# A change to a kernel

A Trainium2 kernel in raw Bass. Each change is traced through the code before it is run; then its result is given, and at the end why.

## The kernel

This version passes the check below. Parts that the changes do not touch are left out, as marked.

~~~python
import concourse.bass as bass
from concourse import mybir
from contextlib import ExitStack
F32 = mybir.dt.float32
BF16 = mybir.dt.bfloat16
U32 = mybir.dt.uint32
ALU = mybir.AluOpType
ACT = mybir.ActivationFunctionType
AX = mybir.AxisListType
P = 128
BATCH, SEQ, C = 4, 1024, 128
T = BATCH * SEQ
# ... lines 13 to 19 left out
class Chain:
    def __init__(self, eng, sem, base=0):
        self.eng, self.sem, self.base, self.n = eng, sem, base, 0
    def link(self, ins):
        self.n += 1
        ins.then_inc(self.sem, 1)
        self.eng.wait_ge(self.sem, self.base + self.n)
# ... lines 27 to 37 left out
    def sb(self, name, shape, dt=F32):
        return self.ctx.enter_context(self.nc.sbuf_tensor(f"{self.name}_{name}", shape, dt))
    def ps(self, name, shape=(P, 512), dt=F32):
        return self.ctx.enter_context(self.nc.psum_tensor(f"{self.name}_{name}", list(shape), dt))
    def sem(self, name):
        self.sems.append(self.nc.alloc_semaphore(f"{self.name}_{name}"))
        return self.sems[-1]
class Norm:
    def __init__(self, nc, s, X, XN, XT, ident, banks):
        self.nc, self.X, self.XN, self.XT, self.ident, self.banks = nc, X, XN, XT, ident, banks
# ... lines 48 to 52 left out
    def vector(self, dve):
# ... lines 54 to 61 left out
        v.tensor_tensor(dev[:], stats[:, :, 1], stats[:, :, 4], ALU.subtract).then_inc(self.chain, 1)
# ... lines 63 to 72 left out
        for i in range(NT):
            v.tensor_scalar(self.XN[:, i], self.X[:, i], mean[:, i:i + 1], self.rstd[:, i:i + 1], ALU.subtract, ALU.mult).then_inc(self.xn_ready, 1)
# ... lines 75 to 89 left out
def descending_rank(nc, c, rank, tmp, v, n):
    c.link(nc.vector.memset(rank[:], 0.0))
    for j in range(n):
        other = v[:, :, j:j + 1]
        if j:
            c.link(nc.vector.tensor_tensor(tmp[:, :, :j], other.to_broadcast([P, v.shape[1], j]), v[:, :, :j], ALU.is_gt))
            c.link(nc.vector.tensor_tensor(rank[:, :, :j], rank[:, :, :j], tmp[:, :, :j], ALU.add))
        if j < n - 1:
            m = n - 1 - j
            c.link(nc.vector.tensor_tensor(tmp[:, :, j + 1:], other.to_broadcast([P, v.shape[1], m]), v[:, :, j + 1:], ALU.is_ge))
            c.link(nc.vector.tensor_tensor(rank[:, :, j + 1:], rank[:, :, j + 1:], tmp[:, :, j + 1:], ALU.add))
def mixer_and_top2(nc, X, XN, XT, ident, x_dram, in_proj_w, A_log, B_mat, C_mat, out_proj_w, ln_w, ln_b, gate_w, gate_b, w1, b1, w2, b2):
    DI, DS = B_mat.shape
# ... lines 103 to 118 stand in the diff
    tr_use = {}
    def use_tr(*names):
        for name in names:
            tr_use[name] = len(tr_use)
# ... lines 123 to 132 left out
    wT_dram = nc.dram_tensor("top2_weights", [E, T], F32).ap()
    with Stage(nc, "mix") as s:
        wiT = s.sb("wiT", [P, 2 * CT * P])
        woT = s.sb("woT", [P, CT, C])
# ... lines 137 to 143 stand in the diff
        wi = q[:, 0:2 * CT * C // 2].rearrange("p (k c) a -> p k (c a)", k=2 * CT)
# ... lines 145 to 162 stand in the diff
        b1s = s.sb("b1s", [P, NH])
        w2s = s.sb("w2s", [P, NH, C])
        b2s = s.sb("b2s", [E, C])
        stats = s.sb("stats", [P, TPB, 6])
# ... lines 167 to 178 left out
        oT = s.sb("oT", [P, 2, GROUP])
        pj, po, ph = ([s.ps(f"{n}{k}") for k in range(2)] for n in ("pj", "po", "ph"))
        acc, tr = s.ps("acc"), s.ps("tr")
        w_in, c_in, w_mm, w_copied, exp_ready, pj_mm, pj_used, scanned, y_ready = (s.sem(n) for n in (
# ... lines 183 to 189 stand in the diff
            "logits_mm", "shifted", "ex_ready", "w_ready", "wt_mm", "wt_copied", "up_mm", "relu_done", "h_ready", "down_mm"))
        acc_mm, o_copied, moe_added = (s.sem(n) for n in ("acc_mm", "o_copied", "moe_added"))
        aff_in, istats_done, ivar_ready, istd_ready, ixn_ready, tr_mm, tr_free = (s.sem(n) for n in (
            "aff_in", "istats_done", "ivar_ready", "istd_ready", "ixn_ready", "tr_mm", "tr_free"))
# ... lines 194 to 196 left out
        with nc.Block() as block:
# ... lines 198 to 229 left out
            def _(pe):
# ... lines 231 to 327 left out
                for k in range(CT):
                    last = nc.tensor.transpose(pj[1][:, k * P:(k + 1) * P], wo[:, k * P:(k + 1) * P], ident[:])
                last.then_inc(w_mm, 1)
# ... lines 331 to 466 left out
            def _(pool):
# ... lines 468 to 477 left out
                    xt = X[:, n * TPG:(n + 1) * TPG]
                    nc.gpsimd.tensor_tensor(xt, xt, XN[:, n * TPG:(n + 1) * TPG], ALU.add).then_inc(moe_added, 1)
                def largest(b):
# ... lines 481 to 486 stand in the diff
                    for m in range(GPB * NH):
                        weigh(b * GPB * NH + m)
                        if m == REACH and b + 2 < BATCH:
# ... lines 490 to 494 left out
                add_out(NG - 1)
                pool.wait_ge(moe_added, NG)
            @block.vector
# ... lines 498 to 524 stand in the diff
                    dr, ct = divmod(k, CT)
                    src = xs[:, ct] if dr == 0 else xs[:, ct, ::-1]
                    c.link(nc.vector.tensor_tensor_scan(S[:, k, LEAD:], decay[:].to_broadcast([P, SEQ]), src, 0.0, ALU.mult, ALU.add))
                def reaches(b):
                    dve.sem_inc(scanned, 1)
                    c.link(redu(mx[:], S[:, :, LEAD:].rearrange("p k (c t) -> p k c t", t=CHUNK), AX.X, ALU.max, apply_absolute_value=True))
                    for dr in range(2):
                        last = tt(reach[:, dr * CT:(dr + 1) * CT], absB[:].unsqueeze(2).to_broadcast([P, CT, NCHUNK, DS]),
                                  mx[:, dr * CT:(dr + 1) * CT].unsqueeze(3).to_broadcast([P, CT, NCHUNK, DS]), ALU.mult)
# ... lines 534 to 558 stand in the diff
                        nc.vector.bn_stats(istats[:, t], X[:, b * TPB + t]).then_inc(istats_done, 1)
                    dve.wait_ge(istats_done, (b + 1) * TPB + 1)
                    c.link(tt(imean[:], istats[:, :, 1], istats[:, :, 4], ALU.add))
                    c.link(tt(idev[:], istats[:, :, 1], istats[:, :, 4], ALU.subtract))
# ... lines 563 to 566 left out
                    stt(ivar[:], ivar[:], 1.0 / C, idev[:], ALU.mult, ALU.add).then_inc(ivar_ready, 1)
                def normalise_in(b):
                    dve.wait_ge(istd_ready, b + 1)
                    c.link(nc.vector.reciprocal(irstd[:], idev[:]))
                    for t in range(TPB):
                        i = b * TPB + t
# ... lines 573 to 596 stand in the diff
                        else:
                            ins.then_inc(y_ready, 1)
                            dve.wait_ge(y_ready, b + 1)
                def add_mixed(b):
# ... lines 601 to 609 left out
                    c.link(tt(dev[:], stats[:, :, 1], stats[:, :, 4], ALU.subtract))
# ... lines 611 to 614 left out
                    stt(var[:], var[:], 1.0 / C, dev[:], ALU.mult, ALU.add).then_inc(var_ready, 1)
                def normalise(b):
                    dve.wait_ge(std_ready, b + 1)
                    c.link(nc.vector.reciprocal(rstd[:], dev[:]))
                    for t in range(TPB):
                        i = b * TPB + t
                        ts(XN[:, i], X[:, i], mean[:, t:t + 1], rstd[:, t:t + 1], ALU.subtract, ALU.mult).then_inc(xn_ready, 1)
                def route(b):
                    dve.wait_ge(logits_mm, b + 1)
                    c.link(tt(lg[:], po[0][:, 0:TPB * E].rearrange("p (t e) -> p t e", e=E), gb[:].unsqueeze(1).to_broadcast([P, TPB, E]), ALU.add))
                    c.link(redu(red[:], lg[:], AX.X, ALU.max))
                    tt(lg[:], lg[:], red[:].to_broadcast([P, TPB, E]), ALU.subtract).then_inc(shifted, 1)
                    dve.wait_ge(ex_ready, b + 1)
                    descending_rank(nc, c, rank, tmp, ex, E)
                    c.link(redu(red[:], ex[:], AX.X, ALU.add))
                    c.link(nc.vector.reciprocal(red[:], red[:]))
                    c.link(tt(ex[:], ex[:], red[:].to_broadcast([P, TPB, E]), ALU.mult))
                    stt(lg[:], rank[:], 1.5, ex[:], ALU.is_lt, ALU.mult).then_inc(w_ready, 1)
# ... lines 633 to 636 left out
                dve.wait_ge(c_in, 48)
                dve.wait_ge(exp_ready, 1)
                c.link(ts(al[:], al[:], -BOUND, -0.01, ALU.max, ALU.min))
                c.link(ts(decay[:], al[:, 0, 0:1], -1.0, None, ALU.mult))
# ... lines 641 to 649 stand in the diff
                c.link(ts(absB[:], B[:], -1.0, None, ALU.mult))
# ... lines 651 to 662 stand in the diff
                reaches(0)
                statistics_in(1)
                gains(0)
# ... lines 666 to 689 left out
def relu_attention(nc, X, XN, XT, ident, Wq, Wk, Wv):
# ... lines 691 to 697 left out
    with Stage(nc, "attn") as s:
# ... lines 699 to 702 left out
        mask = s.sb("mask", [P, GROUP])
# ... lines 704 to 721 left out
        with nc.Block() as block:
# ... lines 723 to 727 left out
            def _(pool):
                nc.gpsimd.memset(zeros[:], 0.0).then_inc(mask_made, 1)
                nc.gpsimd.memset(mask[:], 1.0 / SEQ).then_inc(mask_made, 1)
                pool.wait_ge(mask_made, 2)
                nc.gpsimd.affine_select(out=mask[:], in_=mask[:], compare_op=ALU.is_ge, fill=0.0, base=0,
# ... lines 733 to 735 left out
                with pool.Fori(0, BATCH) as b:
                    pool.wait_ge(head_done, b * H + 2)
                    nc.gpsimd.tensor_copy(xb[:], XT[:, bass.ds(b * SEQ, SEQ)]).then_inc(xb_ready, 1)
                    with pool.Fori(0, H // 2) as h2:
                        for par in range(2):
                            hh = b * H + h2 * 2 + par
                            pool.wait_ge(head_done, hh + 1)
                            nc.gpsimd.tensor_copy(wqk_f[:, par:par + 1], wqk[:, bass.ds(h2 * 2 + par, 1)]).then_inc(wqk_ready, 1)
            @block.tensor
            def _(pe):
                pe.wait_ge(w_in, 48)
                for h in range(H):
                    nc.tensor.matmul(sc[h // 4][:, (h % 4) * C:(h % 4 + 1) * C], wq[:, h], wk[:, h], start=True, stop=True)
                    last = nc.tensor.transpose(sc[2 + h // 4][:, (h % 4) * C:(h % 4 + 1) * C], wv[:, h], ident[:])
                last.then_inc(w_mm, 1)
# ... lines 751 to 754 left out
                pe.sem_inc(head_done, 2)
                with pe.Fori(0, BATCH) as b:
# ... lines 757 to 759 left out
                    for half in range(2):
                        nc.tensor.matmul(op[half][:], ident[:], XT[:, bass.ds(b * SEQ + half * GROUP, GROUP)], start=True, stop=False)
                    with pe.Fori(0, H // 2) as h2:
                        for par in range(2):
# ... lines 764 to 766 left out
                            for half in range(2):
                                nc.tensor.matmul(qp[half][:], wqk_f[:, par], XT[:, bass.ds(b * SEQ + half * GROUP, GROUP)],
                                                 start=True, stop=True).then_inc(q_mm, 1)
                            for m in range(KT):
                                ins = nc.tensor.matmul(sc[2 + m // TPG][:, (m % TPG) * C:(m % TPG + 1) * C], xb[:, m * P:(m + 1) * P],
                                                       wvT[:, bass.ds(h, 1), :].rearrange("p a c -> p (a c)"), start=True, stop=True)
# ... lines 773 to 804 left out
            def _(act):
# ... lines 806 to 811 left out
                with act.Fori(0, BATCH) as b:
                    with act.Fori(0, H // 2) as h2:
# ... lines 814 to 827 left out
            def _(dve):
# ... lines 829 to 833 left out
                dve.sem_inc(x_added, 1)
                with dve.Fori(0, BATCH) as b:
                    with dve.Fori(0, H // 2) as h2:
                        for par in range(2):
# ... lines 838 to 843 left out
                            for k, (_, _, _, w, on_diag) in enumerate(BLOCKS):
                                if on_diag:
                                    dve.wait_ge(s_mm, hh * NB + (k + 1))
                                    nc.vector.scalar_tensor_tensor(sim[:, par, k, 0:w], sc[k % SC][:, 0:w], 0.0, mask[:, 0:w],
# ... lines 848 to 850 left out
                    for half in range(2):
                        dve.wait_ge(t_mm, b * 2 + (half + 1))
                        xt = X[:, bass.ds(b * KT + half * TPG, TPG), :]
                        nc.vector.tensor_tensor(xt, sc[half][:].rearrange("p (t c) -> p t c", c=C), xt, ALU.add).then_inc(x_added, 1)
                dve.wait_ge(x_added, 2 * BATCH + 1)
def moe_grouped(nc, X, XN, XT, ident, router_w, bias, up_w, down_w, shared_up, shared_down):
    E, I = router_w.shape[0], up_w.shape[2]
    G, TOPG, K = 8, 4, 8
    EG = E // G
# ... lines 860 to 871 left out
    with Stage(nc, "grp") as s:
# ... lines 873 to 881 left out
        m1, m2, cnt, rank, tmp = (s.sb(n, [P, TPG, G]) for n in ("m1", "m2", "cnt", "rank", "tmp"))
        top = s.sb("top", [P, TPG, K])
        one = s.sb("one", [P, TPG, 1])
# ... lines 885 to 894 left out
        up_mm, relu_done, sq_done, h_done, down_mm, o_copied, tr_mm, x_added, ch = (s.sem(n) for n in (
# ... lines 896 to 899 left out
        with nc.Block() as block:
# ... lines 901 to 1033 left out
            def _(dve):
                c = Chain(dve, ch)
                tt, ts, stt, red = nc.vector.tensor_tensor, nc.vector.tensor_scalar, nc.vector.scalar_tensor_tensor, nc.vector.tensor_reduce
# ... lines 1037 to 1040 left out
                def rank_step(a, b):
                    for q in range(a, b):
                        other = m1[:, :, q:q + 1]
                        if q:
                            c.link(tt(tmp[:, :, :q], other.to_broadcast([P, TPG, q]), m1[:, :, :q], ALU.is_gt))
                            c.link(tt(rank[:, :, :q], rank[:, :, :q], tmp[:, :, :q], ALU.add))
                        if q < G - 1:
                            c.link(tt(tmp[:, :, q + 1:], other.to_broadcast([P, TPG, G - 1 - q]), m1[:, :, q + 1:], ALU.is_ge))
                            c.link(tt(rank[:, :, q + 1:], rank[:, :, q + 1:], tmp[:, :, q + 1:], ALU.add))
                def route_step(g, k):
                    sg_ = sg[:, g * TPG:(g + 1) * TPG]
                    thr = top[:, :, K - 1:K].to_broadcast([P, TPG, E])
                    if k == 0:
                        dve.wait_ge(sg_ready, g + 1)
                        c.link(tt(sfc[:], sg_, bs[:].unsqueeze(1).to_broadcast([P, TPG, E]), ALU.add))
                        c.link(red(flat(m1), grp(sfc), AX.X, ALU.max))
                    elif k == 1:
                        c.link(tt(grp(eq), grp(sfc), bcast(flat(m1), EG), ALU.is_equal))
# ... lines 1059 to 1073 left out
                    elif k == 9:
                        for i in range(TPG):
                            nc.vector.max(top[:, i], v2[:, i]).then_inc(ch, 1)
                        c.n += TPG
                        dve.wait_ge(ch, c.n)
# ... lines 1079 to 1094 left out
                    elif k == 13:
# ... lines 1096 to 1098 left out
                        dve.sem_inc(c_ready, 1)
# ... lines 1100 to 1128 left out
def selective_scan(nc, X, XN, XT, ident, in_proj_w, conv_w, conv_b, x_proj_w, A_log, D, out_proj_w):
    DI, TAPS = conv_w.shape[0], conv_w.shape[2]
    CT = DI // P
    N = A_log.shape[0]
    PAD = TAPS - 1
    L = 64
# ... lines 1135 to 1138 left out
    ROW = 1 + 2 * N
# ... lines 1140 to 1142 left out
    with Stage(nc, "ssm") as s:
# ... lines 1144 to 1156 left out
        after = s.sb("after", [P, P])
        ones = s.sb("ones", [P, P])
        halves = s.sb("halves", [P, TPB, HALF])
        steps = s.sb("steps", [P, 8])
# ... lines 1161 to 1188 left out
        G = s.sb("G", [P, 2, GROUP])
# ... lines 1190 to 1205 left out
        E_ready, EB_ready, bc_mm, G_ready, sum_mm, Mt_ready, y_mm, y_ready, out_mm, x_added, ch, ach = (s.sem(n) for n in (
# ... lines 1207 to 1211 left out
        with nc.Block() as block:
# ... lines 1213 to 1224 left out
            def _(pool):
# ... lines 1226 to 1230 left out
                nc.gpsimd.memset(steps[:], 1.0).then_inc(made, 1)
# ... lines 1232 to 1236 left out
                def keep(t, pattern, base, mult):
                    nc.gpsimd.affine_select(out=t, in_=t, compare_op=ALU.is_ge, fill=0.0, base=base, pattern=pattern, channel_multiplier=mult).then_inc(made, 1)
# ... lines 1239 to 1249 left out
                for part in range(3):
                    pool.wait_ge(made, 19 + 4 * part)
                    for h in range(HALF):
                        base = -(h * 4 * N + part * N)
                        nc.gpsimd.affine_select(out=selC[:, :, h * L:(h + 1) * L], in_=selC[:, :, h * L:(h + 1) * L], compare_op=ALU.not_equal, fill=1.0,
                                                base=base, pattern=[[-1, N], [0, L]], channel_multiplier=1).then_inc(made, 1)
                        nc.gpsimd.affine_select(out=selR[:, h], in_=selR[:, h], compare_op=ALU.not_equal, fill=1.0,
                                                base=base, pattern=[[0, P // N], [-1, N]], channel_multiplier=1).then_inc(made, 1)
# ... lines 1258 to 1265 left out
                def states(b):
                    for n in range(N):
# ... lines 1268 to 1271 left out
                        nc.gpsimd.tensor_tensor(EB[:, n % 2].rearrange("p (i t) -> p i t", t=L), E[:, n % 2].rearrange("p (i t) -> p i t", t=L),
                                                bcast(Bt[:, b % 2, :, n], L), ALU.mult).then_inc(EB_ready, 1)
# ... lines 1274 to 1280 left out
            def _(pe):
# ... lines 1282 to 1284 left out
                for k in range(CT):
                    nc.tensor.transpose(pj[1][:, k * P:(k + 1) * P], wo[:, k * P:(k + 1) * P], ident[:])
                    last = nc.tensor.transpose(sm[:, k * P:k * P + ROW], wx[:, k * P:(k + 1) * P], ident[0:ROW, 0:ROW])
                last.then_inc(w_mm, 1)
# ... lines 1289 to 1293 left out
                def project(b, n):
# ... lines 1295 to 1300 left out
                    at = b * SEQ + half * GROUP
                    nc.tensor.matmul(pj[n % 2][:], wiT[:, k * P:(k + 1) * P], XT[:, at:at + GROUP], start=True, stop=True).then_inc(pj_mm, 1)
                def front(b):
# ... lines 1304 to 1334 left out
                    nc.tensor.matmul(sm[:, TPB * ROW:TPB * ROW + TPB], after[:], delta[:, par], start=True, stop=True).then_inc(suf_mm, 1)
# ... lines 1336 to 1408 left out
                def states(b):
# ... lines 1410 to 1420 left out
                    for n in range(N):
                        pe.wait_ge(G_ready, b * N + n + 1)
                        nc.tensor.matmul(acc[:], ident[:], G[:, n % 2], start=(n == 0), stop=(n == N - 1)).then_inc(sum_mm, 1)
# ... lines 1424 to 1439 left out
            def _(act):
# ... lines 1441 to 1447 left out
                nc.scalar.activation(wxT[:], sm[:, 0:CT * P].rearrange("p (k c) -> p k c", c=P)[:, :, 0:ROW], ACT.Copy).then_inc(w_copied, 1)
# ... lines 1449 to 1529 left out
            def _(dve):
                c = Chain(dve, ch)
                tt, ts, stt = nc.vector.tensor_tensor, nc.vector.tensor_scalar, nc.vector.scalar_tensor_tensor
# ... lines 1533 to 1559 left out
                def front(b):
# ... lines 1561 to 1564 left out
                    stt(delta[:, par], raw[:, :, 0], 0.0, e1[:], ALU.max, ALU.add).then_inc(delta_ready, 1)
# ... lines 1566 to 1570 left out
                    stt(C3[:, par], b1[:], low2[:], q1[:], ALU.mult, ALU.add).then_inc(C_ready, 1)
# ... lines 1572 to 1574 left out
                    tt(wa[:], negA[:].unsqueeze(1).to_broadcast([P, TPB, N]), bcast(sm[:, TPB * ROW:TPB * ROW + TPB], N), ALU.mult).then_inc(wa_done, 1)
                    if b:
                        dve.wait_ge(Pd_ready, b)
                    for g in range(2):
                        dve.wait_ge(inc_mm, 2 * b + g + 1)
                        c0, m = g * CPG, CPG - g
                        total = (tp[0] if g == 0 else sm)[:].rearrange("p (c t) -> p c t", t=L)[:, 0:m, L - 1]
                        tt(pa[:, :, c0 + 1:c0 + 1 + m], bcast(negA[:], m), total.unsqueeze(1).to_broadcast([P, N, m]), ALU.mult).then_inc(pa_done, 1)
# ... lines 1583 to 1600 left out
                def states(b):
                    for n in range(N):
# ... lines 1603 to 1607 left out
                        tt(G[:, n % 2], cb[n % 2][:], EB[:, n % 2], ALU.mult).then_inc(G_ready, 1)
                        beside(b - 1, n)
                def mask(b):
# ... lines 1611 to 1613 left out
                    tt(Mt[:].rearrange("p i (h t) -> p i h t", h=HALF), acc[:].rearrange("p (i t) -> p i t", t=L).unsqueeze(2).to_broadcast([P, TPB, HALF, L]),
                       le[:].rearrange("p (h t) -> p h t", h=HALF).unsqueeze(1).to_broadcast([P, TPB, HALF, L]), ALU.mult).then_inc(Mt_ready, 1)
                def skip(b, k, g):
                    m = b * 4 + k * 2 + g
                    at = slice(g * GROUP, (g + 1) * GROUP)
                    dve.wait_ge(y_mm, m + 1)
                    stt(yt[:, k, at], xc[:, b, k, at], Ds[:, k:k + 1], tp[g][:], ALU.mult, ALU.add).then_inc(yt_half, 1)
# ... lines 1621 to 1651 left out
def capacity_route(nc, X, XN, XT, ident, router_w, idx, capacity, prefetch):
    E = router_w.shape[0]
    with Stage(nc, "route") as s:
# ... lines 1655 to 1660 left out
        before = s.sb("before", [P, P])
# ... lines 1662 to 1668 left out
        ahead_ready, cnt_mm, cnt_ready, cntT_mm, ch = (s.sem(n) for n in (
            "ahead_ready", "cnt_mm", "cnt_ready", "cntT_mm", "vector_chain"))
        norm = Norm(nc, s, X, XN, XT, ident, bank[2:4])
        with nc.Block() as block:
# ... lines 1673 to 1677 left out
            def _(pool):
                nc.gpsimd.memset(before[:], LEAST).then_inc(made, 1)
                nc.gpsimd.iota(number[:], pattern=[[P, NT]], base=(E - 1) * capacity, channel_multiplier=1).then_inc(made, 1)
                for e in range(E):
                    nc.gpsimd.memset(first[:, e:e + 1], float((e - 1) * capacity)).then_inc(made, 1)
# ... lines 1683 to 1734 left out
            def _(dve):
                c = Chain(dve, ch)
                tt, ts, stt, redu = nc.vector.tensor_tensor, nc.vector.tensor_scalar, nc.vector.scalar_tensor_tensor, nc.vector.tensor_reduce
# ... lines 1738 to 1741 left out
                tt(lg[:], lg[:], red[:].to_broadcast([P, NT, E]), ALU.subtract).then_inc(shifted, 1)
# ... lines 1743 to 1751 left out
                for i in range(NT):
# ... lines 1753 to 1759 left out
                    stt(ahead[:, i % 2, a:b], pb[:, a:b], p_i, before[:], ALU.subtract, ALU.is_lt).then_inc(ahead_ready, 1)
# ... lines 1761 to 1778 left out
def moe_capacity(nc, X, XN, XT, ident, idx, ys_dram, load_next, router_w, W1, b1, W2, b2):
    E, F = W1.shape[0], W1.shape[2]
    KT = F // P
    CAP, ROWS = capacity_rows(E)
# ... lines 1783 to 1789 left out
    with Stage(nc, "cap") as s:
# ... lines 1791 to 1810 left out
        with Stage(nc, "experts") as s1:
# ... lines 1812 to 1822 left out
            with nc.Block() as block:
                @block.gpsimd
                def _(pool):
                    pool.wait_ge(cleared, 16 * (E - 1))
                    for i in range(NT):
                        nc.gpsimd.indirect_dma_start(xs_dram, bass.IndirectOffsetOnAxis(ap=idx[:, i:i + 1], axis=0), XN[:, i], None).then_inc(sent, 16)
# ... lines 1829 to 1938 left out
def delta_rule(nc, X, XN, XT, ident, idx, ys_dram, routed_experts, W_qkvb, W_o, ln_g, ln_b, next_gate_w, gates):
    S = BATCH
    D_ = 64
    NH = W_o.shape[1] // D_
    JT = SEQ // P
# ... lines 1944 to 1958 left out
    ROWS = NORM + 2 * S
# ... lines 1960 to 1962 left out
    with Stage(nc, "delta") as s:
# ... lines 1964 to 1971 left out
        with Stage(nc, "wload") as s1:
# ... lines 1973 to 1978 left out
            w_in, w_mm, w_copied, wb_zero, x_added, stats_done, var_ready, std_ready, xn_ready, t_mm, xt_ready, ch = (s1.sem(n) for n in (
# ... lines 1980 to 1992 left out
            with nc.Block() as block:
# ... lines 1994 to 1998 left out
                def _(pool):
                    for i in range(NT):
                        nc.gpsimd.indirect_dma_start(XN[:, i], None, ys_dram, bass.IndirectOffsetOnAxis(ap=idx[:, i:i + 1], axis=0)).then_inc(back_in[i // TPG], 16)
# ... lines 2002 to 2009 left out
                def _(pe):
# ... lines 2011 to 2018 left out
                    for part in range(3):
                        for a in range(NCH):
                            last = nc.tensor.transpose(pw[part * 2 + a // 4][:, (a % 4) * P:(a % 4 + 1) * P], wn[:, part, a], ident[:])
                    last.then_inc(w_mm, 1)
# ... lines 2023 to 2033 left out
                def _(act):
# ... lines 2035 to 2041 left out
                    def weights(part):
                        for half in range(2):
# ... lines 2044 to 2047 left out
                            for sh in range(SHIFTS):
# ... lines 2049 to 2051 left out
                                last = nc.scalar.activation(dst[..., 0:D_ - sh], src[..., sh:], ACT.Copy)
                            last.then_inc(w_copied, 1)
# ... lines 2054 to 2071 left out
                def _(dve):
                    c = Chain(dve, ch)
                    tt, ts, stt = nc.vector.tensor_tensor, nc.vector.tensor_scalar, nc.vector.scalar_tensor_tensor
                    def statistics(g):
# ... lines 2076 to 2082 left out
                        tt(mean[:, own], stats[:, own, 1], stats[:, own, 4], ALU.add).then_inc(ch, 1)
                        tt(dev[:, own], stats[:, own, 1], stats[:, own, 4], ALU.subtract).then_inc(ch, 1)
                        tt(var[:, own], stats[:, own, 2], stats[:, own, 5], ALU.add).then_inc(ch, 1)
                        c.n += 3
                        dve.wait_ge(ch, c.n)
                        ts(mean[:, own], mean[:, own], 0.5, None, ALU.mult).then_inc(ch, 1)
                        stt(dev[:, own], dev[:, own], 0.25, dev[:, own], ALU.mult, ALU.mult).then_inc(ch, 1)
                        c.n += 2
                        dve.wait_ge(ch, c.n)
                        stt(var[:, own], var[:, own], 1.0 / C, dev[:, own], ALU.mult, ALU.add).then_inc(var_ready, 1)
# ... lines 2093 to 2107 left out
        with Stage(nc, "dots") as s1:
# ... lines 2109 to 2148 left out
            with nc.Block() as block:
                @block.gpsimd
                def _(pool):
                    pool.wait_ge(h_out, 16)
                    for I in range(NI):
                        for pos in made_by["pool"]:
# ... lines 2155 to 2158 left out
                            at = 0
# ... lines 2160 to 2246 left out
                def _(dve):
                    tt, stt = nc.vector.tensor_tensor, nc.vector.scalar_tensor_tensor
# ... lines 2249 to 2279 left out
        with Stage(nc, "alg") as s1:
# ... lines 2281 to 2290 left out
            b_mm, b_ready, ch, alpha_ready, alpha_mm = (s1.sem(n) for n in ("b_mm", "b_ready", "vector_chain", "alpha_ready", "alpha_mm"))
            with nc.Block() as block:
# ... lines 2293 to 2296 left out
                def _(pe):
                    for par in range(2):
                        for jj in range(JT // 2):
                            last = nc.tensor.matmul(pb[jj * Q32:(jj + 1) * Q32, :], wb2[:, par], XTj[:, :, 2 * jj + par], start=(par == 0), stop=(par == 1))
                    last.then_inc(b_mm, 1)
                    for (t, r), i in PAIRS.items():
                        pe.wait_ge(alpha_ready, i + 1)
                        last = nc.tensor.transpose(pa[i // 4][:, (i % 4) * P:(i % 4 + 1) * P], alphaT[:, i], ident[:])
# ... lines 2305 to 2384 left out
        with Stage(nc, "out") as s1:
# ... lines 2386 to 2394 left out
            total, away, spread, dev, rstd, shift = (s1.sb(n, [P, JT, S]) for n in ("total", "away", "spread", "dev", "rstd", "shift"))
# ... lines 2396 to 2409 left out
            with nc.Block() as block:
# ... lines 2411 to 2558 left out
                def _(dve):
# ... lines 2560 to 2566 left out
                    ts, stt = nc.vector.tensor_scalar, nc.vector.scalar_tensor_tensor
# ... lines 2568 to 2650 left out
def sinkhorn_gates(nc, ident, v, coef):
# ... lines 2652 to 2655 left out
    ROWS = BATCH * E
    EIGHT = 8
    OB = 4
    with Stage(nc, "sink") as s:
        ones = s.sb("ones", [P, P])
        vp = s.sb("vp", [P, TPB, BATCH, E])
        col = s.sb("col", [P, BATCH, E])
        row = s.sb("row", [P, NT])
        rowm = s.sb("rowm", [P, NT, 1])
        place = s.sb("place", [P, SEQ])
# ... lines 2666 to 2668 left out
        left = s.sb("left", [ROWS, 2, SEQ])
# ... lines 2670 to 2677 left out
        sp_, ct, rk = s.ps("sums"), s.ps("chosenT"), s.ps("rank")
        made, v_ready, sums_mm, vt_mm, left_ready, spot_ready, chosen_mm, hit_ready = (s.sem(n) for n in (
            "made", "v_ready", "sums_mm", "vt_mm", "left_ready", "spot_ready", "chosen_mm", "hit_ready"))
        rank_mm, best_ready, consts, vp_ready, ch = (s.sem(n) for n in ("rank_mm", "best_ready", "consts", "vp_ready", "vector_chain"))
        with nc.Block() as block:
# ... lines 2683 to 2714 left out
            def _(dve):
                c = Chain(dve, ch)
                tt, ts, stt, redu = nc.vector.tensor_tensor, nc.vector.tensor_scalar, nc.vector.scalar_tensor_tensor, nc.vector.tensor_reduce
# ... lines 2718 to 2736 left out
                for k in range(TAKEN // EIGHT):
                    top = best[:, k * EIGHT:(k + 1) * EIGHT]
# ... lines 2739 to 2773 left out
        out_mm, vec_added, part_ready, pool_added, ch, fold, x_out = (s.sem(n) for n in (
            "out_mm", "vec_added", "part_ready", "pool_added", "vector_chain", "fold", "x_out"))
# ... lines 2776 to 2836 left out
        X = s.sb("x", [P, NT, C])
# ... lines 2838 to 2885 left out
~~~

## The check

Each version is built for the chip and then run in the instruction-level simulator with its race detector on. The run must end, and the outputs must be finite and agree with the reference within bounds. A version can fail by a data race, a semaphore race, a deadlock, NaN or inf, wrong values, a read of memory that it has not written, or a refusal by the build. The simulator fills memory that was never written with NaN and refuses most reads of bytes that still belong to an earlier tile.

## Change 1, to the kernel above

~~~diff
--- before.py
+++ after.py
@@ -103,16 +103,21 @@
     CT = DI // P
     NSEG = 2 * CT
     BOUND = 10.0
-    QUAD = 4
+    QUAD, EIGHT, PARTY = 4, 8, 16
     E, H = w1.shape[0], w1.shape[2]
     HT = H // P
     NH = E * HT
     TPB = SEQ // P
     GPB = SEQ // GROUP
     HB, RB, CB = 5, 3, 6
-    LEAD, CHUNK = 32, 256
+    LEAD, CHUNK = 32, 128
     NCHUNK = SEQ // CHUNK
     WINDOW, ROW = LEAD + CHUNK, LEAD + SEQ
+    ENTRIES = NSEG * DS
+    RADIX = 128
+    STEP = CHUNK * RADIX
+    SINGLE, SEVERAL = NCHUNK * STEP, 2 * NCHUNK * STEP
+    LAST_CODE = ((NSEG - 1) * ROW + SEQ - CHUNK) * RADIX + RADIX - 1
     LAG = 3
     OUT_COPY_AT, OUT_TURN_AT = 2, 5
     LAST_TURN, NORM_IN, PROJECT, MIXED, GATES, STD, TURN_IN, LOGITS, EXP, REACH, SPREAD_W = 1, 2, 4, 9, 10, 13, 15, 18, 21, 20, 27
@@ -137,7 +142,7 @@
         al, B, Cm, absB, nCB, lim = (s.sb(n, [P, CT, DS]) for n in ("al", "B", "Cm", "absB", "nCB", "lim"))
         gain = s.sb("gain", [P, CT])
         decay = s.sb("decay", [P, 1])
-        limS, nCBS = (s.sb(n, [P, NSEG, DS]) for n in ("limS", "nCBS"))
+        limS, nCBS = (s.sb(n, [P, 1 + ENTRIES]) for n in ("limS", "nCBS"))
         d0 = s.sb("d0", [P, SEQ, 2])
         d1 = s.sb("d1", [P, SEQ, 2])
         q = s.sb("q", [P, SEQ, 2])
@@ -145,18 +150,19 @@
         wo = q[:, SEQ // 2:SEQ // 2 + DI // 2].rearrange("p c a -> p (c a)")
         xs, gate, y = (s.sb(n, [P, CT, SEQ]) for n in ("xs", "gate", "y"))
         S = s.sb("S", [P, NSEG, ROW])
-        G = s.sb("G", [P, NSEG, SEQ])
+        G = s.sb("G", [P, NSEG, ROW])
         S_flat, G_flat = S[:].rearrange("p k t -> p (k t)"), G[:].rearrange("p k t -> p (k t)")
         mx = s.sb("mx", [P, NSEG, NCHUNK])
         reach = s.sb("reach", [P, NSEG, NCHUNK, DS])
         most = s.sb("most", [P, NSEG * NCHUNK * DS])
-        bit = s.sb("bit", [1, NSEG, DS])
-        place = s.sb("place", [1, NSEG, NCHUNK, DS])
-        flags, placed = (s.sb(n, [1, NSEG, NCHUNK, DS]) for n in ("flags", "placed"))
-        count, place_f, one, many = (s.sb(n, [1, NSEG, DS]) for n in ("count", "place_f", "one", "many"))
-        mask_f = s.sb("mask_f", [1, 2, NSEG])
-        masks = s.sb("masks", [1, 2, NSEG], mybir.dt.int32)
-        places = s.sb("places", [1, NSEG * DS], mybir.dt.int32)
+        bit, first_code, several = (s.sb(n, [1, NSEG, DS]) for n in ("bit", "first_code", "several"))
+        place, flags = (s.sb(n, [1, NSEG, NCHUNK, DS]) for n in ("place", "flags"))
+        total, found, begin = (s.sb(n, [1, NSEG, DS]) for n in ("total", "found", "begin"))
+        left = s.sb("left", [1, 2, ENTRIES])
+        listed = s.sb("listed", [1, ENTRIES])
+        mask_f = s.sb("mask_f", [1, 1 + NSEG])
+        masks = s.sb("masks", [1, 1 + NSEG], mybir.dt.int32)
+        codes = s.sb("codes", [1, ENTRIES], mybir.dt.int32)
         gw = s.sb("gw", [P, E])
         gb = s.sb("gb", [P, E])
         w1s = s.sb("w1s", [P, E, H])
@@ -183,7 +189,8 @@
             "w_in", "c_in", "w_mm", "w_copied", "exp_ready", "pj_mm", "pj_used", "scanned", "y_ready"))
         reach_ready, most_ready, out_mm, x_added, ch, apart = (s.sem(n) for n in (
             "reach_ready", "most_ready", "out_mm", "x_added", "vector_chain", "apart"))
-        fix = [s.sem(f"fix{b}") for b in range(BATCH)]
+        fix, bounded, traced = ([s.sem(f"{n}{b}") for b in range(BATCH)] for n in ("fix", "bounded", "traced"))
+        tables = s.sem("tables")
         gates_in, w1_in, w2_in, stats_done, var_ready, std_ready, xn_ready = (s.sem(n) for n in (
             "gates_in", "w1_in", "w2_in", "stats_done", "var_ready", "std_ready", "xn_ready"))
         logits_mm, shifted, ex_ready, w_ready, wt_mm, wt_copied, up_mm, relu_done, h_ready, down_mm = (s.sem(n) for n in (
@@ -481,6 +488,13 @@
                     pool.wait_ge(reach_ready, b + 1)
                     pool.sem_inc(apart, 1)
                     nc.gpsimd.partition_all_reduce(most[:], reach[:].rearrange("p s c d -> p (s c d)"), P, bass.bass_isa.ReduceOp.max).then_inc(most_ready, 1)
+                for c_ in range(NCHUNK):
+                    nc.gpsimd.memset(place[:, :, c_], float(SINGLE + c_ * STEP))
+                for d in range(DS):
+                    nc.gpsimd.memset(bit[:, :, d:d + 1], float(1 << d))
+                    for k in range(NSEG):
+                        last = nc.gpsimd.memset(first_code[:, k, d:d + 1], float(k * ROW * RADIX + k * DS + d + 1))
+                last.then_inc(tables, 1)
                 largest(0)
                 largest(1)
                 for b in range(BATCH):
@@ -498,27 +512,49 @@
             def _(dve):
                 c = Chain(dve, ch)
                 tt, ts, stt, redu = nc.vector.tensor_tensor, nc.vector.tensor_scalar, nc.vector.scalar_tensor_tensor, nc.vector.tensor_reduce
-                def correct(b, k, d, many):
+                last_at = [nc.alloc_register(mybir.EngineType.DVE, f"last_at{i}") for i in range(QUAD)]
+                last_col = [nc.alloc_register(mybir.EngineType.DVE, f"last_col{i}") for i in range(QUAD)]
+                def none_pending():
+                    for i in range(QUAD):
+                        dve.reg_mov(last_at[i], 0)
+                        dve.reg_mov(last_col[i], 0)
+                def add_pending(b):
+                    for i in range(QUAD):
+                        at = dve.snap(last_at[i], min_val=0, max_val=(NSEG - 1) * ROW + SEQ - CHUNK)
+                        col = dve.snap(last_col[i], min_val=0, max_val=ENTRIES)
+                        gk = G_flat[:, bass.ds(at, CHUNK)]
+                        last = stt(gk, q[:, i * WINDOW + LEAD:(i + 1) * WINDOW, 1], nCBS[:, bass.ds(col, 1)], gk, ALU.mult, ALU.add)
+                    last.then_inc(bounded[b], 1)
+                def correct_four(b, n):
+                    code = [dve.value_load(codes[0:1, bass.ds(n * QUAD + i, 1)], min_val=0, max_val=LAST_CODE) for i in range(QUAD)]
+                    dve.wait_ge(traced[b], n + 1)
+                    add_pending(b)
+                    for i in range(QUAD):
+                        dve.reg_mov(last_at[i], code[i] >> 7)
+                        dve.reg_mov(last_col[i], code[i] & (RADIX - 1))
+                    for i in range(QUAD):
+                        at = dve.snap(last_at[i], min_val=0, max_val=(NSEG - 1) * ROW + SEQ - CHUNK)
+                        col = dve.snap(last_col[i], min_val=0, max_val=ENTRIES)
+                        sk, L = S_flat[:, bass.ds(at, WINDOW)], limS[:, bass.ds(col, 1)]
+                        ts(d1[:, i * WINDOW:(i + 1) * WINDOW, 0], sk, -1.0, L, ALU.mult, ALU.add)
+                        last = ts(d1[:, i * WINDOW:(i + 1) * WINDOW, 1], sk, L, None, ALU.add)
+                    last.then_inc(bounded[b], 1)
+                    dve.wait_ge(bounded[b], n * 2 + 2)
+                    nc.vector.tensor_tensor_scan(q[:, 0:QUAD * WINDOW].rearrange("p t a -> p (t a)"), d0[:, 0:QUAD * WINDOW].rearrange("p t a -> p (t a)"),
+                                                 d1[:, 0:QUAD * WINDOW].rearrange("p t a -> p (t a)"), 0.0, ALU.mult, ALU.min).then_inc(traced[b], 1)
+                def correct_row(b, k, d):
                     n = k * DS + d
-                    done = (many * NSEG * DS + n) * 3
-                    if many:
-                        steps, lead = SEQ, 0
-                        sk = S_flat[:, bass.ds(k * ROW + LEAD, SEQ)]
-                        gk = G_flat[:, bass.ds(k * SEQ, SEQ)]
-                    else:
-                        steps, lead = WINDOW, LEAD
-                        at = dve.value_load(places[0:1, bass.ds(n, 1)], min_val=0, max_val=SEQ - CHUNK)
-                        sk = S_flat[:, bass.ds(k * ROW + at, WINDOW)]
-                        gk = G_flat[:, bass.ds(k * SEQ + at, CHUNK)]
-                    L = limS[:].rearrange("p k d -> p (k d)")[:, bass.ds(n, 1)]
-                    w = nCBS[:].rearrange("p k d -> p (k d)")[:, bass.ds(n, 1)]
-                    ts(d1[:, 0:steps, 0], sk, -1.0, L, ALU.mult, ALU.add)
-                    ts(d1[:, 0:steps, 1], sk, L, None, ALU.add).then_inc(fix[b], 1)
+                    done = n * 3
+                    sk = S_flat[:, bass.ds(k * ROW + LEAD, SEQ)]
+                    gk = G_flat[:, bass.ds(k * ROW, SEQ)]
+                    L, w = limS[:, bass.ds(n + 1, 1)], nCBS[:, bass.ds(n + 1, 1)]
+                    ts(d1[:, :, 0], sk, -1.0, L, ALU.mult, ALU.add)
+                    ts(d1[:, :, 1], sk, L, None, ALU.add).then_inc(fix[b], 1)
                     dve.wait_ge(fix[b], done + 1)
-                    nc.vector.tensor_tensor_scan(q[:, 0:steps].rearrange("p t a -> p (t a)"), d0[:, 0:steps].rearrange("p t a -> p (t a)"),
-                                                 d1[:, 0:steps].rearrange("p t a -> p (t a)"), 0.0, ALU.mult, ALU.min).then_inc(fix[b], 1)
+                    nc.vector.tensor_tensor_scan(q[:].rearrange("p t a -> p (t a)"), d0[:].rearrange("p t a -> p (t a)"),
+                                                 d1[:].rearrange("p t a -> p (t a)"), 0.0, ALU.mult, ALU.min).then_inc(fix[b], 1)
                     dve.wait_ge(fix[b], done + 2)
-                    stt(gk, q[:, lead:steps, 1], w, gk, ALU.mult, ALU.add).then_inc(fix[b], 1)
+                    stt(gk, q[:, :, 1], w, gk, ALU.mult, ALU.add).then_inc(fix[b], 1)
                 def scan(b, k):
                     if k % CT == 0:
                         dve.wait_ge(pj_used, 8 * b + 4)
@@ -534,25 +570,34 @@
                     last.then_inc(reach_ready, 1)
                 def gains(b):
                     for k in range(NSEG):
-                        c.link(ts(G[:, k], S[:, k, LEAD:], gain[:, k % CT:k % CT + 1], None, ALU.mult))
+                        c.link(ts(G[:, k, 0:SEQ], S[:, k, LEAD:], gain[:, k % CT:k % CT + 1], None, ALU.mult))
                 def take_masks(b):
                     dve.wait_ge(most_ready, b + 1)
-                    c.link(ts(flags[:], most[0:1].rearrange("p (s c d) -> p s c d", c=NCHUNK, d=DS), BOUND * 0.999, None, ALU.is_gt))
-                    tt(placed[:], flags[:], place[:], ALU.mult).then_inc(ch, 1)
-                    redu(count[:], flags[:].rearrange("p s c d -> p s d c"), AX.X, ALU.add).then_inc(ch, 1)
+                    if b == 0:
+                        dve.wait_ge(tables, 1)
+                    c.link(stt(flags[:], most[0:1].rearrange("p (s c d) -> p s c d", c=NCHUNK, d=DS), BOUND * 0.999, place[:], ALU.is_gt, ALU.mult))
+                    c.link(redu(total[:], flags[:].rearrange("p s c d -> p s d c"), AX.X, ALU.add))
+                    stt(several[:], total[:], float(SEVERAL), bit[:], ALU.is_ge, ALU.mult).then_inc(ch, 1)
+                    c.link(stt(found[:], total[:], float(SEVERAL), total[:], ALU.is_lt, ALU.mult))
+                    c.n += 1
+                    dve.wait_ge(ch, c.base + c.n)
+                    redu(mask_f[:, 1:], several[:], AX.X, ALU.add).then_inc(ch, 1)
+                    stt(begin[:], found[:], 0.0, first_code[:], ALU.is_gt, ALU.mult).then_inc(ch, 1)
                     c.n += 2
                     dve.wait_ge(ch, c.base + c.n)
-                    redu(place_f[:], placed[:].rearrange("p s c d -> p s d c"), AX.X, ALU.add).then_inc(ch, 1)
-                    stt(one[:], count[:], 1.0, bit[:], ALU.is_equal, ALU.mult).then_inc(ch, 1)
-                    stt(many[:], count[:], 1.5, bit[:], ALU.is_gt, ALU.mult).then_inc(ch, 1)
-                    c.n += 3
+                    redu(mask_f[:, 0:1], mask_f[:, 1:], AX.X, ALU.add).then_inc(ch, 1)
+                    tt(left[:, 0].rearrange("p (s d) -> p s d", d=DS), found[:], begin[:], ALU.add).then_inc(ch, 1)
+                    c.n += 2
                     dve.wait_ge(ch, c.base + c.n)
-                    redu(mask_f[:, 0], one[:], AX.X, ALU.add).then_inc(ch, 1)
-                    redu(mask_f[:, 1], many[:], AX.X, ALU.add).then_inc(ch, 1)
-                    nc.vector.tensor_copy(places[:], place_f[:].rearrange("p s d -> p (s d)")).then_inc(ch, 1)
-                    c.n += 3
-                    dve.wait_ge(ch, c.base + c.n)
-                    c.link(nc.vector.tensor_copy(masks[:], mask_f[:]))
+                    nc.vector.tensor_copy(masks[:], mask_f[:]).then_inc(ch, 1)
+                    c.n += 1
+                    for i in range(ENTRIES // EIGHT):
+                        top = listed[:, i * EIGHT:(i + 1) * EIGHT]
+                        c.link(nc.vector.max(top, left[:, i % 2]))
+                        if i + 1 < ENTRIES // EIGHT:
+                            c.link(nc.vector.match_replace(left[:, (i + 1) % 2], top, left[:, i % 2], 0.0))
+                    c.link(ts(listed[:], listed[:], float(SINGLE), 0.0, ALU.subtract, ALU.max))
+                    c.link(nc.vector.tensor_copy(codes[:], listed[:]))
                 def statistics_in(b):
                     dve.wait_ge(x_in[b], 16)
                     for t in range(TPB):
@@ -573,24 +618,42 @@
                         ts(XN[:, i], X[:, i], imean[:, t:t + 1], irstd[:, t:t + 1], ALU.subtract, ALU.mult).then_inc(ixn_ready, 1)
                 def corrections(b):
                     dve.sem_inc(apart, 1)
-                    for many in range(2):
+                    dve.sem_inc(traced[b], 1)
+                    none_pending()
+                    with dve.Fori(0, ENTRIES // PARTY) as party:
+                        leader = dve.value_load(codes[0:1, bass.ds(party * PARTY, 1)], min_val=0, max_val=LAST_CODE)
+                        with dve.If(leader > 0):
+                            with dve.Fori(0, PARTY // QUAD) as four:
+                                correct_four(b, party * (PARTY // QUAD) + four)
+                            dve.sem_inc(apart, 1)
+                        with dve.Else():
+                            dve.sem_inc(traced[b], PARTY // QUAD)
+                            dve.sem_inc(bounded[b], 2 * (PARTY // QUAD))
+                    dve.wait_ge(traced[b], ENTRIES // QUAD + 1)
+                    add_pending(b)
+                    dve.wait_ge(bounded[b], 2 * (ENTRIES // QUAD) + 1)
+                    any_row = dve.value_load(masks[0:1, 0:1], min_val=0, max_val=NSEG * (2 ** DS - 1))
+                    with dve.If(any_row > 0):
                         with dve.Fori(0, NSEG) as k:
-                            mask = dve.value_load(masks[0:1, many, bass.ds(k, 1)], min_val=0, max_val=2 ** DS - 1)
+                            mask = dve.value_load(masks[0:1, bass.ds(k + 1, 1)], min_val=0, max_val=2 ** DS - 1)
                             for quad in range(DS // QUAD):
                                 with dve.If((mask & (((1 << QUAD) - 1) << (quad * QUAD))) > 0):
                                     for d in range(quad * QUAD, (quad + 1) * QUAD):
                                         with dve.If((mask & (1 << d)) > 0):
-                                            correct(b, k, d, many)
+                                            correct_row(b, k, d)
                                         with dve.Else():
                                             dve.sem_inc(fix[b], 3)
                                     dve.sem_inc(apart, 1)
                                 with dve.Else():
                                     dve.sem_inc(fix[b], 3 * QUAD)
+                        dve.sem_inc(apart, 1)
+                    with dve.Else():
+                        dve.sem_inc(fix[b], 3 * ENTRIES)
                 def gated(b):
                     dve.wait_ge(pj_used, 8 * b + 8)
-                    dve.wait_ge(fix[b], 2 * NSEG * DS * 3)
+                    dve.wait_ge(fix[b], NSEG * DS * 3)
                     for ct in range(CT):
-                        c.link(tt(y[:, ct], G[:, ct], G[:, CT + ct, ::-1], ALU.add))
+                        c.link(tt(y[:, ct], G[:, ct, 0:SEQ], G[:, CT + ct, SEQ - 1::-1], ALU.add))
                         ins = tt(y[:, ct], y[:, ct], gate[:, ct], ALU.mult)
                         if ct < CT - 1:
                             c.link(ins)
@@ -641,9 +704,6 @@
                 c.link(ts(d0[:, :, 0], al[:, 0, 0:1].to_broadcast([P, SEQ]), 1.0, None, ALU.mult))
                 c.link(nc.vector.memset(d0[:, :, 1], -1.0))
                 c.link(nc.vector.memset(S[:, :, 0:LEAD], 0.0))
-                for c_ in range(NCHUNK):
-                    last = nc.vector.memset(place[:, :, c_], float(c_ * CHUNK))
-                c.link(last)
                 c.link(stt(nCB[:], Cm[:], -0.5, B[:], ALU.mult, ALU.mult))
                 c.link(redu(gain[:], nCB[:], AX.X, ALU.add))
                 c.link(ts(gain[:], gain[:], -1.0, None, ALU.mult))
@@ -651,12 +711,12 @@
                 c.link(tt(absB[:], absB[:], B[:], ALU.max))
                 c.link(ts(lim[:], absB[:], 1e-30, None, ALU.max))
                 c.link(nc.vector.reciprocal(lim[:], lim[:]))
+                nc.vector.memset(limS[:, 0:1], 1.0)
+                nc.vector.memset(nCBS[:, 0:1], 0.0)
                 for dr in range(2):
-                    c.link(ts(limS[:, dr * CT:(dr + 1) * CT], lim[:], BOUND, None, ALU.mult))
-                    c.link(nc.vector.tensor_copy(nCBS[:, dr * CT:(dr + 1) * CT], nCB[:]))
-                for d in range(DS):
-                    last = nc.vector.memset(bit[:, :, d:d + 1], float(1 << d))
-                c.link(last)
+                    half = slice(1 + dr * CT * DS, 1 + (dr + 1) * CT * DS)
+                    c.link(ts(limS[:, half], lim[:].rearrange("p k d -> p (k d)"), BOUND, None, ALU.mult))
+                    c.link(nc.vector.tensor_copy(nCBS[:, half], nCB[:].rearrange("p k d -> p (k d)")))
                 dve.wait_ge(gates_in, 32)
                 for k in range(NSEG):
                     scan(0, k)
~~~

### Trace

1. Hunks in order.
 - Constants: CHUNK 256 to 128, plus RADIX, STEP, SINGLE, SEVERAL, LAST_CODE, ENTRIES.
 - Buffers: limS and nCBS gain a leading column, and G gets row pitch ROW. The tables place, first_code, left, listed and codes are new or reshaped.
 - Semaphores: bounded[b], traced[b] and tables are new.
 - gpsimd now builds place, bit and first_code.
 - Vector: `correct` splits into `add_pending`, `correct_four` and `correct_row`. `take_masks` sorts codes, `corrections` loops over parties, and `gated` waits for a smaller fix count. Setup fills column 0 of limS and nCBS.

2. Sizes. `gated` waits on pj_used at 8b+8, and xs plus gate over two groups gives 4*CT, so CT = 2 and NSEG = 4. DS is not printed. The form `code & (RADIX - 1)` needs ENTRIES at most 127, and DS = 16 gives ENTRIES 64, four parties and 16 fours. ROW is 1056, WINDOW 160, NCHUNK 8, STEP 16384, SINGLE 131072 and SEVERAL 262144.

3. Are the codes exact? A single hit in chunk c totals 131072 + 16384c, at most 245760, below SEVERAL. Two hits total at least 262144. The largest first_code is 3*1056*128 + 64 = 405568, and the sum stays far below 2^24, where the Trainium skill's "VectorE: DVE Perf Modes" page puts the limit of exact integers. After subtracting SINGLE, entry (k=0, c=0, d=0) gives 1, which is above 0. Empty entries go to -131072 and are clamped to 0. Encoding and decoding agree.

4. Bounds. The largest at is 3*1056 + 896 = 4064. S ends at 4064 + 160 = 4224 = 4*1056, which fits. G ends at 4192. Column 64 is the last of 65. In `gated`, `SEQ - 1::-1` reads 1023 down to 0, so G's unwritten pad columns are not touched.

5. Tables. The gpsimd memsets are followed by `last.then_inc(tables, 1)`, and `dve.wait_ge(tables, 1)` stands before the first use of place. The old vector memsets and their links went together, so no wait is orphaned.

6. take_masks. `several` increments, `found` is linked, and the count is then raised with a wait, so both have landed. mask_f[1:] and begin come next with count 2 and a wait. Then mask_f[0] and left[0] follow with another. The copy to masks raises c.n without waiting, but the first max link waits for the full count. Each match_replace writes the other half of left and is linked, as is each max. Replacing 0 by 0 among ties does no harm.

7. Semaphore counts. `dve.sem_inc(traced[b], 1)` sets 1. Four n = 0 waits traced >= 1, `add_pending` brings bounded to 1, the last bound ts to 2, the wait asks for 2, and the scan makes traced 2. Four n = 7 waits 8, bounded reaches 16, and the wait is 16. A skipped party adds 4 and 8. After the loop traced is 17 and the wait is 17; bounded goes to 33 and the wait is 33. The skipped row path adds 3*64 = 192, which `gated` wants. No hang appears here.

8. d1 and q between fours. d1 is rewritten after the traced wait, so after the scan that read it. q is rewritten after bounded 2n+2, which follows the pending reads. Both are ordered. One scan spans four windows and carries state across a boundary, but 32 lead steps precede each used part. Whether the remainder is small depends on decay, as it did with a zero start.

9. Now the inside of `add_pending`. Four instructions run back to back: `last = stt(gk, q[...], nCBS[...], gk, ALU.mult, ALU.add)`. Each reads and writes gk = G_flat[at : at+128]. Only the last one increments, and no wait lies between them. Can two of them share at? The first call follows `none_pending()`, which moves 0 into every last_at, so all four have at = 0. Instruction 1 then reads G_flat[0:128], which instruction 0 has just written.

10. Is that read ordered by the queue? The Trainium skill's Vector page says the drain between operations does not make a same-engine read-after-write safe, and that a semaphore or one intervening vector operation removes the stale read. Here the next instruction is the dependent one. This kernel's other vector dependencies carry a link or a wait: `tmp` then `rank` in descending_rank are linked, and the old `correct` had its previous stt covered by the next fix wait before gk was read again. The four new ones have nothing.

11. Does it also occur with real entries? Codes sort by at first and by column within it. Entries of one segment that exceed in the same chunk but have different d share at and sit side by side in the list. A middle four can therefore hold four entries on one gk. The final `add_pending(b)` after the loop runs with zeros even when no party was taken. So the unordered update happens in every batch.

12. A second question on the first call: what is in q? The pending reads take rows 32..159, 192..319, 352..479 and 512..639 of column 1. The staging view wi covers rows 0..255 and wo rows 512..639 with CT = 2. Rows 256..479 have no printed writer before the first scan into q. A zero weight does not cancel NaN, and a version can fail by a read of memory that it has not written. Lines that might fill q are left out, so this is likely but rests on them.

13. Setup: the two column-0 memsets carry no increment. They are disjoint from the linked writes behind them, and the linked vector instructions that follow finish later on the same engine, long before `add_pending` reads column 0.

14. Weighing: encoding, counts and bounds close. Two faults remain, and both meet at the second stt of the first `add_pending`. The unordered read and write of the same G columns follows from printed lines on every schedule. The unwritten part of q depends on an inferred CT and unseen lines, and would show as a read of memory that it has not written. The forecast is a data race on G, with a read of unwritten q as the nearest alternative.

Verdict before the run: it fails with a data race (chance of passing: 15 in 100).

### Result

The version failed with a data race.

~~~text
RaceCondition: Single-core race (core 0)
READ(mix_G) without proper synchronization with prior op WRITE(mix_G) which is DVE instruction #106, but this READ is only synchronized with DVE instructions through #105.
Prior Instruction I-2569 : DVE TensorScalarPtr out=[dt.float32@mix_G_set:R[DVE_tmp_2567][[4224, 128], [1, 128]]] in=[dt.float32@mix_q_set+65:[[2048, 128], [2, 128]], dt.float32@mix_nCBS_set:R[DVE_tmp_2572][[65, 128], [1, 1]], dt.float32@mix_G_set:R[DVE_tmp_2567][[4224, 128], [1, 128]]] op0=AluOpType.mult reverse0=False op1=AluOpType.add reverse1=False apply_transpose=False is_tensor_scalar_addr=False is_scalar_tensor_tensor=True is_tensor_tensor_scan=False negate_second_output=False 
Current Instruction I-2582 : DVE TensorScalarPtr out=[dt.float32@mix_G_set:R[DVE_tmp_2580][[4224, 128], [1, 128]]] in=[dt.float32@mix_q_set+385:[[2048, 128], [2, 128]], dt.float32@mix_nCBS_set:R[DVE_tmp_2585][[65, 128], [1, 1]], dt.float32@mix_G_set:R[DVE_tmp_2580][[4224, 128], [1, 128]]] op0=AluOpType.mult reverse0=False op1=AluOpType.add reverse1=False apply_transpose=False is_tensor_scalar_addr=False is_scalar_tensor_tensor=True is_tensor_tensor_scan=False negate_second_output=False 
~~~

## Trying a fix

Steps 9 and 10 found this: the read `I-2582` (`mix_q_set+385`, i = 1) follows the write `I-2569` (`mix_q_set+65`, i = 0, DVE #106) on the same `mix_G` columns, synchronized only through #105. Step 12's gap in `q`, likely NaN, is filled too.

~~~diff
--- before.py
+++ after.py
@@ -519,15 +519,15 @@
                         dve.reg_mov(last_at[i], 0)
                         dve.reg_mov(last_col[i], 0)
-                def add_pending(b):
+                def add_pending(b, done):
                     for i in range(QUAD):
                         at = dve.snap(last_at[i], min_val=0, max_val=(NSEG - 1) * ROW + SEQ - CHUNK)
                         col = dve.snap(last_col[i], min_val=0, max_val=ENTRIES)
                         gk = G_flat[:, bass.ds(at, CHUNK)]
-                        last = stt(gk, q[:, i * WINDOW + LEAD:(i + 1) * WINDOW, 1], nCBS[:, bass.ds(col, 1)], gk, ALU.mult, ALU.add)
-                    last.then_inc(bounded[b], 1)
+                        stt(gk, q[:, i * WINDOW + LEAD:(i + 1) * WINDOW, 1], nCBS[:, bass.ds(col, 1)], gk, ALU.mult, ALU.add).then_inc(bounded[b], 1)
+                        dve.wait_ge(bounded[b], done + (i + 1))
                 def correct_four(b, n):
                     code = [dve.value_load(codes[0:1, bass.ds(n * QUAD + i, 1)], min_val=0, max_val=LAST_CODE) for i in range(QUAD)]
                     dve.wait_ge(traced[b], n + 1)
-                    add_pending(b)
+                    add_pending(b, n * (QUAD + 1))
                     for i in range(QUAD):
                         dve.reg_mov(last_at[i], code[i] >> 7)
@@ -540,5 +540,5 @@
                         last = ts(d1[:, i * WINDOW:(i + 1) * WINDOW, 1], sk, L, None, ALU.add)
                     last.then_inc(bounded[b], 1)
-                    dve.wait_ge(bounded[b], n * 2 + 2)
+                    dve.wait_ge(bounded[b], n * (QUAD + 1) + (QUAD + 1))
                     nc.vector.tensor_tensor_scan(q[:, 0:QUAD * WINDOW].rearrange("p t a -> p (t a)"), d0[:, 0:QUAD * WINDOW].rearrange("p t a -> p (t a)"),
                                                  d1[:, 0:QUAD * WINDOW].rearrange("p t a -> p (t a)"), 0.0, ALU.mult, ALU.min).then_inc(traced[b], 1)
@@ -629,8 +629,7 @@
                         with dve.Else():
                             dve.sem_inc(traced[b], PARTY // QUAD)
-                            dve.sem_inc(bounded[b], 2 * (PARTY // QUAD))
+                            dve.sem_inc(bounded[b], (QUAD + 1) * (PARTY // QUAD))
                     dve.wait_ge(traced[b], ENTRIES // QUAD + 1)
-                    add_pending(b)
-                    dve.wait_ge(bounded[b], 2 * (ENTRIES // QUAD) + 1)
+                    add_pending(b, (QUAD + 1) * (ENTRIES // QUAD))
                     any_row = dve.value_load(masks[0:1, 0:1], min_val=0, max_val=NSEG * (2 ** DS - 1))
                     with dve.If(any_row > 0):
@@ -714,4 +713,5 @@
                 nc.vector.memset(limS[:, 0:1], 1.0)
                 nc.vector.memset(nCBS[:, 0:1], 0.0)
+                c.link(nc.vector.memset(q[:, CT * C:SEQ // 2], 0.0))
                 for dr in range(2):
                     half = slice(1 + dr * CT * DS, 1 + (dr + 1) * CT * DS)
~~~

Every pending update now lands before the next reads G. A four adds 4 + 1 to `bounded`, a skipped party 20, and the last call waits up to 84, so the counts close. The memset fills rows 256 to 511 of `q`, between the two staging views. Risks are register use by the added waits, a left-out user of those rows, and the accuracy of the chained windows, which the race hid. A pass is more likely than not. Chance of passing: 70 in 100.

The patched version passed the check.

The pass confirms that a completed wait between updates clears the race. It does not show that the memset of `q` was needed: step 12 rests on left-out lines, and no run tested that hunk alone. The patched version was not run on a chip. It cures the fault, but gives up back-to-back issue even where offsets differ. The wait after the fourth update inside a four is more than needed, since the later wait for 5n + 5 counts it.

## Why change 1 failed

The rule that decides the case comes from the message and from the Trainium skill's VectorE page: queue order and the drain do not make a same-engine read-after-write safe. The old `correct` was protected by its next wait on `fix[b]`, whose count included the previous stt.

A chip would likely be harmed (not run). Column 0 carries weight 0, so four empty entries lose nothing if G and q are finite. Real entries of one segment with different d in one chunk share `at`, and a stale tail would drop an addition; so would an empty entry, whose `at` is 0, directly behind a real entry at 0.

The trace in hindsight. The forecast was right. Steps 9 and 10 decided it, and both hold. The sizes inferred in step 2 are borne out: the message prints pitch 4224 for G, which is 4*1056, and 65 for nCBS, so ENTRIES is 64. The counts recompute: 245760, 405568, 4224, 4192, and 17, 33 and 192. Step 12 rested on left-out lines, and the results leave it open: the first run stopped at the race, and the patched version fills rows 256 to 511 of `q` before any update reads them, so it cannot tell whether they were unwritten.

To carry over. When one deferred update becomes several back-to-back read-modify-writes at register-held offsets on the Vector engine, check whether the ranges of two updates can overlap, initial register values included. If they can, check that a completion wait counting the earlier write, or an explicit drain, stands before the later read.
